# A change to a kernel

A Trainium2 kernel in raw Bass. Each change is traced through the code before it is run; then its result is given, and at the end why.

## The inputs

From the reference program:

~~~python
kernel_name = 'mk_xattn_ffn_d2_seqx_r8_a2c2e6'
~~~

The reference program's inputs, by name, type and shape:

~~~text
x: float32 [4, 256, 128]
ctx_1024: float32 [4, 256, 128]
mask_BxSxS2_ik1: int32 [4, 256, 256]
L0_xattn_wq: float32 [128, 128]
L0_xattn_bq: float32 [128]
L0_xattn_wk: float32 [128, 128]
L0_xattn_bk: float32 [128]
L0_xattn_wv: float32 [128, 128]
L0_xattn_bv: float32 [128]
L0_xattn_wo: float32 [128, 128]
L0_xattn_bo: float32 [128]
L0_xattn_pos_bias: float32 [256, 256]
L0_xattn_gamma: float32 [128]
L0_xattn_beta: float32 [128]
L0_xattn_w1: float32 [128, 512]
L0_xattn_b1: float32 [512]
L0_xattn_w2: float32 [512, 128]
L0_xattn_b2: float32 [128]
L0_ffn_w_gate: float32 [512, 128]
L0_ffn_w_up: float32 [512, 128]
L0_ffn_w_down: float32 [128, 512]
L1_xattn_Wq: float32 [128, 128]
L1_xattn_bq: float32 [128]
L1_xattn_Wk: float32 [128, 128]
L1_xattn_bk: float32 [128]
L1_xattn_Wv: float32 [128, 128]
L1_xattn_bv: float32 [128]
L1_xattn_Wo: float32 [128, 128]
L1_xattn_bo: float32 [128]
L1_ffn_w_red: float32 [128, 16]
L1_ffn_wg: float32 [8, 16]
L1_ffn_W1: float32 [8, 128, 256]
L1_ffn_b1: float32 [8, 256]
L1_ffn_W2: float32 [8, 256, 128]
L1_ffn_b2: float32 [8, 128]
~~~

## The kernel

This version passes the check below. Parts that the changes do not touch are left out, as marked.

~~~python
from contextlib import ExitStack
import concourse.bass as bass
import numpy as np
from concourse import mybir
F32, F16, BF16 = mybir.dt.float32, mybir.dt.float16, mybir.dt.bfloat16
I32, U32 = mybir.dt.int32, mybir.dt.uint32
ACT = mybir.ActivationFunctionType
ALU = mybir.AluOpType
AX = mybir.AxisListType
P = 128
B, T, D = 4, 256, 128
TILES = T // P
WINDOW = 32
HID = 512
HC = HID // P
NH, DK = 16, 8
PRING = 8
KRING = 4
QUADS = NH // 4
NE, EH, NG = 8, 256, 16
EC = EH // P
EPS = 1e-5
MAGIC = 12582912.0
# ... lines 24 to 30 stand in the diff
        ("wo1", D), ("m1", NE * EH), ("m2", EC * NE * D)]
SEG = {}
NW = 0
for _name, _n in SEGS:
    SEG[_name] = (NW, NW + _n)
    NW += _n
BSEGS = [("qkv", 3 * D), ("bo", D), ("b1", HID), ("b2", D), ("bq", QUADS * P), ("bv", D), ("bo1", D)]
BSEG = {}
NB = 0
for _name, _n in BSEGS:
    BSEG[_name] = (NB, NB + _n)
    NB += _n
NBC = NB // P
LO_ROW = 32
CSEGS = [("ident", P), ("esel", NBC), ("lo_b", 1), ("iota", 2 * NE), ("lo_q", 1), ("lo_k", 1), ("lo_2", 1), ("lo_16", 1), ("sel", P),
         ("band", 2 * T), ("cols", 3), ("parity", 2), ("wredT", P), ("wgT", NE)]
CSEG = {}
NC_ = 0
for _name, _n in CSEGS:
    CSEG[_name] = (NC_, NC_ + _n)
    NC_ += _n
LN_IN, LN_A, LN_OUT, LN_FFN, LN_ATT, LN_MOE = range(6)
NLN = 6
SEL_ROW = 32
R_IN, R_A, R_ATT = range(3)
NMR_TURN = {LN_FFN: 0, LN_MOE: 1}
T_EMB, T_Y, T_A, T_QUANT, T_QUERY, T_TAIL = range(6)
C_EMB, C_Y, C_A, C_QUERY, C_TAIL = range(5)
def nth(stage, b):
    return stage * B + b + 1
def nth_norm(ln, b):
    if ln in (LN_OUT, LN_FFN):
        return nth(LN_OUT, 0) + 4 * (b // 2) + 2 * (ln - LN_OUT) + b % 2
    return nth(ln, b)
ROOTS = [(LN_IN, (0,)), (LN_IN, (1,)), (LN_IN, (2,)), (LN_IN, (3,)), (LN_A, (0,)), (LN_A, (1,)), (LN_A, (2, 3)),
         (LN_OUT, (0, 1)), (LN_FFN, (0, 1)), (LN_OUT, (2, 3)), (LN_FFN, (2, 3)),
         (LN_ATT, (0, 1)), (LN_ATT, (2, 3)),
         (LN_MOE, (0,)), (LN_MOE, (1,)), (LN_MOE, (2,)), (LN_MOE, (3,))]
def nth_root(ln, b):
    return 1 + [b in bs and of == ln for of, bs in ROOTS].index(True)
def nth_shift(ln, b):
    return b // 2 + 1 if ln == LN_FFN else B // 2 + b + 1
MAXIMA = ["row 0", "row 1", "gate 0", "row 2", "row 3", "gate 1", "gate 2", "gate 3", "gate 4", "gate 5", "gate 6", "gate 7"]
def nth_max(kind, n):
    return MAXIMA.index(f"{kind} {n}") + 1
def nth_scale(b, row):
    return B // 2 + b + 1 if row else b // 2 + 1
def nth_of_tail(stage, b, moe):
    return stage * B + 2 * b + (2 if moe else 1)
TAIL_START = 22
TAIL_STEPS = (0, 2, 4, 6, 10, 13, 15)
TAIL_ROWS = 9
POOL_ROOTS = (6, 10)
M1_AT = (3, 4, 5, 6)
M2_AT = (8, 9, 10, 12)
def tail_place(n, k):
    return divmod(4 * n + k - TAIL_START, 4 * QUADS)
def tail_at(n, k):
# ... lines 89 to 95 stand in the diff
ctxT_ready kproj ka_hi ka_ready vproj va_ready kz_ready emb kT_mm kmax kmaxb kdiag kshift ek ekv eb_hi eb_lo numden
ysig y attn_mm hid_mm hid_hi hid_ready ff_mm xb nb x1 amax amaxc ascale q1 q1T_ready gscale gu_mm
silu g q2 q2_act q2T_mm q2T_ready down_mm x2 q_mm qa_hi qa_ready s_mm smax spread shift_mm qb st_mm probs pv oT
pmask masked_h part_y oR_mm oden attn wo1_mm x3 logit_mm top8 topix onehot expsum score wsel ohT_mm ohT oh_mm oh xm_hi xm moe_h
gelu gelu_hi gelu_ready moe_o y_out turned cols_hi cols_ready ln_moments ln_vareps ln_rstd
ln_stats rows_ready rows_act ln_nmr router_step logits
""".split()
def build_program(nc, x, ctx_rows, ctx_cols, mask, consts, pos, gamma, beta, bias, kbias, mbias, ffw, weights, out):
    scope = ExitStack()
    with scope:
        def sb(name, shape, dt=F32):
            return scope.enter_context(nc.sbuf_tensor(name, shape, dt))
        sig = {n: scope.enter_context(nc.semaphore(n)) for n in SIGNALS}
        ps = scope.enter_context(nc.psum_tensor("ps", [P, 8, 512], F32))
        x_in = sb("x_in", [P, B, TILES, D])
        ctx_in = sb("ctx_in", [P, B, TILES, D])
        cst = sb("cst", [P, NC_])
        gamma_b = sb("gamma_b", [P, D])
        beta_b = sb("beta_b", [P, D])
        brow16 = sb("brow16", [P, P], F16)
        esel = sb("esel", [P, NBC], F16)
        kb16 = sb("kb16", [P, QUADS * P], F16)
        mbias16 = sb("mbias16", [P, EH + D + 2 * D], F16)
        out_bias = mbias16[:, EH + D:EH + 3 * D]
        wf = sb("wf", [P, HID + SEG["m1"][0]])
        stage = sb("stage", [P, NE * EH])
        stage2 = sb("stage2", [P, NE * EH])
        bias_in = sb("bias_in", [2 * LO_ROW, P])
        bias_h = sb("bias_h", [2 * LO_ROW, P], F16)
        kb_in = sb("kb_in", [2, QUADS * P])
        kb_h = sb("kb_h", [2, QUADS * P], F16)
        mask_in = wf[:, 0:B * TILES * T].bitcast(I32).rearrange("p (b t n) -> p b t n", b=B, t=TILES)
        w16 = sb("w16", [P, 2, NW], F16)
        ffw16 = sb("ffw16", [P, 3, HID], F16)
        ident = cst[:, CSEG["ident"][0]:CSEG["ident"][1]]
        id16 = sb("id16", [P, P], F16)
        idbig = sb("idbig", [P, P], BF16)
        ones32 = sb("ones32", [P, P])
        ones16 = sb("ones16", [P, T], F16)
        all_masked = sb("all_masked", [P, 2])
        mask_sums = sb("mask_sums", [P, 4])
        silu_junk = sb("silu_junk", [P, 1])
        halfs = sb("halfs", [P, 2 * NE])
        roots = sb("roots", [P, NE])
        minus_ones = sb("minus_ones", [P, NE])
        def c(name, rows=P):
            a, b_ = CSEG[name]
            return cst[0:rows, a:b_]
        def wf32(name):
            a, b_ = SEG[name]
            if name in ("m1", "m2"):
                return stage[:, :] if name == "m1" else stage2[:, :]
# ... lines 148 to 151 left out
        def chosen(name, k, n):
            at = BSEG[name][0] // P + k
            return esel[:, at:at + 1].to_broadcast([P, n])
# ... lines 155 to 165 left out
        mbias_in = taken(gate_pt, at, EH + D, 2 * NE)
        at += EH + D
        mbias_h = taken(gate_pt, at, (EH + D) // 2, 2 * NE).bitcast(F16)
# ... lines 169 to 179 left out
        wgsq = sb("wgsq", [NG, NE])
        wnorm = sb("wnorm", [P, 5, NE])
        router = sb("router", [P, NE])
        logits = sb("logits", [P, B, TILES, NE])
        router16 = sb("router16", [P, 2, NE], F16)
# ... lines 185 to 209 left out
        half = B * TILES * 2 * D
        eb = eb_oT[:, 0:half].rearrange("p (b t n) -> p b t n", b=B, t=TILES)
        oT = eb_oT[:, :].rearrange("p (b q n) -> p b q n", b=B, q=QUADS)
        ffw_in = eb_oT[:, half:half + 3 * HID].rearrange("p (k n) -> p k n", k=3)
# ... lines 214 to 218 left out
        eb16 = hid_xm[:, 0:2 * half].rearrange("p (a b t n) -> p a b t n", a=2, b=B, t=TILES)
        qh = eb_oT[:, 0:half].bitcast(F16).rearrange("p (b h n) -> p b h n", b=B, h=QUADS)
# ... lines 221 to 223 left out
        oh = half_b[:, :].rearrange("p (a e n) -> p a e n", a=2, e=NE)
# ... lines 225 to 228 left out
        xm_mem = (wf[:, 0:NE * T], stage[:, :])
        xm = [m.bitcast(F16).rearrange("p (a e n) -> p a e n", a=2, e=NE) for m in xm_mem]
# ... lines 231 to 237 left out
        colmask = colmask.rearrange("p b n -> p (b n)").bitcast(BF16).rearrange("p (b n) -> p b n", b=B)
        amax = sb("amax", [P, B, 4, TILES])
        fac = sb("fac", [P, B, 3, TILES])
        qd_mem = sb("qd_mem", [P, B * P])
        kdiag = qd_mem[:, :].rearrange("p (b n) -> p b n", b=B)
        qT = qd_mem[:, :].bitcast(F16).rearrange("p (b n) -> p b n", b=B)
        kz = taken(gate_pt, PRING * TILES * T, KRING * 4 * T // 2).bitcast(F16).rearrange(
            "p (r h n) -> p r h n", r=KRING, h=4)
        mx = sb("mx", [P, B, NH, TILES])
        spread = sb("spread", [P, 2, TILES, P], F16)
        qb = sb("qb", [P, 2, T], F16)
        oden = sb("oden", [P, B, TILES, NH])
        top8 = sb("top8", [P, B, TILES, 8])
        topix = sb("topix", [P, B, TILES, 8], U32)
        ntop = sb("ntop", [P, B, TILES])
        onehot = sb("onehot", [P, B, TILES, 2 * NE], F16)
        ejunk = sb("ejunk", [P, B, TILES, NE])
        esum = sb("esum", [P, B, TILES])
        score = sb("score", [P, B, TILES])
        parity = sb("parity", [P, B, TILES, 2])
        wsel = sb("wsel", [P, B, TILES, 2])
        ohT = sb("ohT", [P, B, T], F16)
        def bank(b, k):
            return ps[:, 2 * b + k, :]
        def score_bank(u):
            return ps[:, u % 2, :]
        def tail_bank(b):
            return ps[:, 7 if b < B - 1 else 6, :]
        def pair(b):
            return ps[:, 2 * b:2 * b + 2, :]
        block = scope.enter_context(nc.Block())
        @block.sync
        def _(sp):
            for b in range(B):
                sp.dma_start(x_in[:, b], x[b]).then_inc(sig[f"l_x{b}"], 16)
            sp.dma_start(wf32("qkv"), weights[:, SEG["qkv"][0]:SEG["qkv"][1]]).then_inc(sig["l_qkv"], 16)
            sp.dma_start(posw[:, :, :], pos).then_inc(sig["l_pos"], 16)
            sp.dma_start(cst[:, CSEG["iota"][0]:], consts[:, CSEG["iota"][0]:]).then_inc(sig["l_cst"], 16)
            sp.dma_start(wf32("wo"), weights[:, SEG["wo"][0]:SEG["wo"][1]]).then_inc(sig["l_wo"], 16)
            sp.dma_start(ffw_in[:, :, :], ffw).then_inc(sig["l_ffw"], 16)
            sp.dma_start(gamma_b[:, :], gamma.partition_broadcast(P)).then_inc(sig["l_gb"], 16)
            sp.dma_start(beta_b[:, :], beta.partition_broadcast(P)).then_inc(sig["l_gb"], 16)
            for name in ("w1", "w2"):
                a, z = SEG[name]
                sp.dma_start(wf32(name), weights[:, a:z]).then_inc(sig["l_" + name], 16)
            sp.dma_start(kb_in[:, :], kbias).then_inc(sig["l_mbias"], 16)
            sp.dma_start(mbias_in[:, :], mbias).then_inc(sig["l_mbias"], 16)
            sp.dma_start(ctxT_in, ctx_cols).then_inc(sig["l_ctxT"], 16)
            for name in ("wk", "wv", "wq", "wo1", "m1", "m2"):
                a, z = SEG[name]
                sp.dma_start(wf32(name), weights[:, a:z]).then_inc(sig["l_" + name], 16)
            sp.wait_ge(sig["qkv_lo"], 1)
# ... lines 290 to 295 stand in the diff
            sp.wait_ge(sig["l_out"], 16 * B)
        @block.gpsimd
        def _(pool):
            nc.gpsimd.memset(ones32[:, :], 1.0)
            nc.gpsimd.memset(ones16[:, :], 1.0)
            nc.gpsimd.memset(halfs[:, :], -0.5)
            nc.gpsimd.memset(minus_ones[:, :], -1.0)
            nc.gpsimd.memset(all_masked[:, 0:1], -(T - 1) * BIG)
            nc.gpsimd.memset(all_masked[:, 1:2], -(T - 1) * 4 * BIG)
            nc.gpsimd.memset(roots[:, :], 0.5).then_inc(sig["ones_ready"], 1)
            nc.gpsimd.memset(ones_cols[:, :, :], 0.0).then_inc(sig["cols_zero"], 1)
            pool.wait_ge(sig["cols_zero"], 1)
            nc.gpsimd.memset(ones_cols[0:2, :, :], 1.0)
            nc.gpsimd.memset(mbias16[:, :], 0.0)
            nc.gpsimd.memset(ohT[:, :, :], 0.0).then_inc(sig["cols_zero"], 1)
            def rstd_of(ln, *bs):
                cols = slice(bs[0], bs[-1] + 1)
                pool.wait_ge(sig["ln_moments"], nth_norm(ln, bs[-1]))
                if ln == LN_MOE:
                    nc.gpsimd.tensor_scalar(nmean[:, ln, bs[0], :], moments[:, ln, bs[0], :, 0], -1.0, 0.0, ALU.mult, ALU.add)
                nc.gpsimd.tensor_scalar(vareps[:, ln, cols, :], moments[:, ln, cols, :, 1], EPS, 1.0, ALU.add,
                                        ALU.mult).then_inc(sig["ln_vareps"], 1)
                pool.wait_ge(sig["ln_vareps"], nth_root(ln, bs[0]))
                nc.gpsimd.tensor_tensor(rstd[:, ln, cols, :].rearrange("p b t -> p (b t)"),
                                        vareps[:, ln, cols, :].rearrange("p b t -> p (b t)"),
                                        halfs[:, 0:len(bs) * TILES], ALU.pow).then_inc(sig["ln_rstd"], 1)
            def rows_shift(ln, b):
                pool.wait_ge(sig["ln_rstd"], nth_root(ln, b))
                nc.gpsimd.tensor_tensor(nmr[:, ln, b, :], nmean[:, ln, b, :], rstd[:, ln, b, :], ALU.mult)\
                    .then_inc(sig["ln_nmr"], 1)
            def split_lo(name, n):
                a, z = SEG[name]
                pool.wait_ge(sig["w_hi"], n)
                nc.gpsimd.tensor_tensor(w16[:, 1, a:z], wf32(name), w16[:, 0, a:z], ALU.subtract)\
                    .then_inc(sig["w_lo_pool"], 1)
            def split_lo_quarter(name, n, quarter):
                a, z = SEG[name]
                step = (z - a) // 4
                cols = slice(quarter * step, (quarter + 1) * step)
                pool.wait_ge(sig["w_hi"], n)
                nc.gpsimd.tensor_tensor(w16[:, 1, a:z][:, cols], wf32(name)[:, cols], w16[:, 0, a:z][:, cols], ALU.subtract)\
                    .then_inc(sig["w_lo_pool"], 1)
            for b in range(B):
                rstd_of(LN_IN, b)
            pool.wait_ge(sig["l_cst"], 16)
            nc.gpsimd.tensor_tensor(wgsq[:, :], c("wgT", NG), c("wgT", NG), ALU.mult).then_inc(sig["wgsq"], 1)
            for b in range(B):
                pool.wait_ge(sig["eb_hi"], b + 1)
                nc.gpsimd.tensor_tensor(eb16[:, 1, b], eb[:, b], eb16[:, 0, b], ALU.subtract).then_inc(sig["eb_lo"], 1)
            def gated(b):
                pool.wait_ge(sig["ysig"], b + 1)
                nc.gpsimd.tensor_tensor(y[:, b], th[:, b], rden[:, b], ALU.mult).then_inc(sig["y"], 1)
# ... lines 348 to 386 left out
            for b in range(B):
                ins = nc.gpsimd.tensor_tensor(resmask[:, b], resmask[:, b], colmask[:, b].unsqueeze(1).to_broadcast(
# ... lines 389 to 416 left out
            def shift_rows(n):
                b, quad = divmod(n, QUADS)
                pool.wait_ge(sig["smax"], 4 * n + 4)
                if n >= 2:
                    pool.wait_ge(sig["shift_mm"], n - 1)
                for t in range(TILES):
                    ins = nc.gpsimd.tensor_scalar(
                        spread[:, n % 2, t].rearrange("p (g r) -> p g r", g=4)[:, :, 28:32],
                        mx[:, b, 4 * quad:4 * quad + 4, t:t + 1].to_broadcast([P, 4, 4]),
# ... lines 426 to 463 left out
        def _(act):
            nc_act = nc.scalar.activation
            act.dma_start(ctx_in[:, 0], ctx_rows[:, 0]).then_inc(sig["l_c0"], 16)
            act.dma_start(bias_in[:, :], bias).then_inc(sig["l_bias"], 16)
            act.dma_start(cst[:, 0:CSEG["iota"][0]], consts[:, 0:CSEG["iota"][0]]).then_inc(sig["l_id"], 16)
# ... lines 469 to 499 left out
            act.wait_ge(sig["l_ffw"], 16)
# ... lines 501 to 512 left out
            act.wait_ge(sig["l_mbias"], 32)
# ... lines 514 to 520 left out
            act.wait_ge(sig["l_ctxT"], 16)
# ... lines 522 to 606 left out
            gate(4)
            gate(5)
            round_gated(0)
            round_gated(1)
            gate(6)
            gate(7)
            gated_columns(0)
            gated_columns(1)
            round_gated(2)
            round_gated(3)
            gated_columns(2)
            gated_columns(3)
            key_hi(0, 1)
            act.wait_ge(sig["resmask"], 2)
            query_columns(0)
            query_columns(1)
            for b in range(1, B):
                key_hi(b, 1)
            split_hi("m2")
            query_columns(2)
            query_columns(3)
            for b in range(B):
                act.wait_ge(sig["q_mm"], b + 1)
                nc_act(qh[:, b].rearrange("p h n -> p (h n)"), pair(b).rearrange("p a n -> p (a n)"), ACT.Copy)\
                    .then_inc(sig["qa_hi"], 1)
            def out_copy(m):
                act.wait_ge(sig["pv"], 2 * m + 2)
                b, half = divmod(m, 2)
                nc_act(oT[:, b, 2 * half:2 * half + 2].rearrange("p h n -> p (h n)"), ps[:, 4 + m % 2, :], ACT.Copy)\
                    .then_inc(sig["oT"], 1)
            def tail_rows(b):
                act_rows(LN_MOE, b, lambda t: x3[:, b, t])
            def tail_act(b, step):
                tb = tail_bank(b)
                if step == 2:
                    act.wait_ge(sig["turned"], nth_of_tail(T_TAIL, b, False))
                    nc_act(colsY[:, 0, b], tb[:, 0:T], ACT.Copy).then_inc(sig["cols_hi"], 1)
                if step == 4:
                    act.wait_ge(sig["turned"], nth_of_tail(T_TAIL, b, True))
                    nc_act(colsN[:, 0, b], tb[:, 0:T], ACT.Copy).then_inc(sig["cols_hi"], 1)
                if step == 6:
                    act.wait_ge(sig["topix"], b + 1)
                    for t in range(TILES):
                        ins = nc_act(ejunk[:, b, t], logits[:, b, t], ACT.Exp, bias=ntop[:, b, t:t + 1],
                                     accum_out=esum[:, b, t:t + 1])
                    ins.then_inc(sig["expsum"], 1)
                    act.wait_ge(sig["ohT_mm"], b + 1)
                    nc_act(ohT[0:2 * NE, b], tb[0:2 * NE, 0:T], ACT.Copy).then_inc(sig["ohT"], 1)
            def shifted_query(n):
                act.wait_ge(sig["shift_mm"], n + 1)
                if n >= 2:
                    act.wait_ge(sig["st_mm"], 4 * (n - 1))
# ... lines 659 to 668 stand in the diff
                for k in range(4):
                    head = 4 * n + k
                    if k == 2 and n + 1 < B * QUADS:
                        shifted_query(n + 1)
                    act.wait_ge(sig["st_mm"], head + 1)
                    if head >= PRING:
                        act.wait_ge(sig["pv"], (head - PRING) // 4 + 1)
                    nc_act(pt[:, head % PRING].rearrange("p t n -> p (t n)"), ps[:, 2 + head % 2, :], ACT.Exp,
                           scale=DK ** -0.5).then_inc(sig["probs"], 1)
                    if tail_at(n, k):
# ... lines 679 to 686 stand in the diff
            def gelu(b):
                act.wait_ge(sig["moe_h"], b + 1)
                nc_act(gelu32[:, b].rearrange("p c n -> p (c n)"), bank(b, 0), ACT.Gelu).then_inc(sig["gelu"], 1)
                act.wait_ge(sig["gelu"], b + 1)
                nc_act(gelu16[:, 0, b], gelu32[:, b], ACT.Copy).then_inc(sig["gelu_hi"], 1)
            tail_act(2, 4)
            tail_act(2, 6)
            tail_act(3, 2)
            onehot_copy(2, 0)
            gelu(0)
            onehot_copy(2, 1)
            gelu(1)
            tail_rows(3)
            tail_act(3, 4)
            tail_act(3, 6)
            onehot_copy(3, 0)
            onehot_copy(3, 1)
            gelu(2)
            gelu(3)
        @block.vector
        def _(dve):
            V = nc.vector
            def ln_stats(ln, b, src):
                for t in range(TILES):
                    ins = V.bn_stats(stats[:, ln, b, t], src(t))
                ins.then_inc(sig["ln_stats"], 1)
            def ln_moments(ln, b):
                dve.wait_ge(sig["ln_stats"], nth_norm(ln, b))
                for t in range(TILES):
                    ins = V.bn_aggr(moments[:, ln, b, t], stats[:, ln, b, t])
                ins.then_inc(sig["ln_moments"], 1)
            def ln_rows(ln, b, src):
                dve.wait_ge(sig["ln_rstd"], nth_root(ln, b))
                for t in range(TILES):
                    ins = V.tensor_scalar(rows[:, b, t], src(t), moments[:, ln, b, t, 0:1], rstd[:, ln, b, t:t + 1],
                                          ALU.subtract, ALU.mult)
                ins.then_inc(sig["rows_ready"], 1)
            def lo_part(dst, src, hi, done):
                V.tensor_tensor(dst, src, hi, ALU.subtract).then_inc(sig[done], 1)
            def split_lo(name, n):
                a, z = SEG[name]
                dve.wait_ge(sig["w_hi"], n)
                lo_part(w16[:, 1, a:z], wf32(name), w16[:, 0, a:z], "w_lo")
            V.memset(brow16[:, :].bitcast(F32), 0.0)
            V.memset(kb16[:, :].bitcast(F32), 0.0).then_inc(sig["bias_split"], 1)
            def biases():
                dve.wait_ge(sig["l_bias"], 16)
                V.tensor_copy(bias_h[:, :], bias_in[:, :]).then_inc(sig["bias_split"], 1)
                dve.wait_ge(sig["l_id"], 16)
                V.tensor_copy(esel[:, :], c("esel"))
                dve.wait_ge(sig["bias_split"], 2)
                V.scalar_tensor_tensor(brow16[0:2 * LO_ROW, :], bias_h[:, :], c("lo_b", 2 * LO_ROW), bias_in[:, :], ALU.mult,
# ... lines 739 to 789 left out
            dve.wait_ge(sig["l_pos"], 16)
            dve.wait_ge(sig["l_cst"], 16)
# ... lines 792 to 810 left out
            V.tensor_copy(kb16[SEL_ROW:SEL_ROW + 1, :].rearrange("p (k n) -> p k n", k=QUADS),
                          c("sel")[SEL_ROW:SEL_ROW + 1].unsqueeze(1).to_broadcast([1, QUADS, P])).then_inc(sig["id_ready"], 1)
# ... lines 813 to 822 left out
            V.tensor_copy(wnorm[:, 0:2], bank(3, 1)[:, T + NE:T + 3 * NE].rearrange("p (a n) -> p a n", a=2))
# ... lines 824 to 843 left out
            dve.wait_ge(sig["l_gb"], 32)
            dve.wait_ge(sig["rows_ready"], nth(R_IN, B - 1))
            V.tensor_tensor(xb[:, :, :, :].rearrange("p b t n -> p (b t) n"), x_in[:, :, :, :].rearrange("p b t n -> p (b t) n"),
                            beta_b[:, :].unsqueeze(1).to_broadcast([P, B * TILES, D]), ALU.add).then_inc(sig["xb"], 1)
# ... lines 848 to 899 left out
            def row_scales(first):
                two = slice(first, first + 2)
                quant_scale(two, 0, nth_max("row", first + 1))
                V.tensor_tensor(fac[:, two, 0:2, :], amax[:, two, 0:1, :].to_broadcast([P, 2, 2, TILES]),
                                mean[:, 0:2].unsqueeze(1).unsqueeze(3).to_broadcast([P, 2, 2, TILES]), ALU.mult)\
# ... lines 905 to 922 left out
            dve.wait_ge(sig["l_mask"], 16)
# ... lines 924 to 933 left out
            V.scalar_tensor_tensor(mbias16[0:2 * NE, 0:EH + D], mbias_h[:, :], c("lo_16", 2 * NE), mbias_in[:, :], ALU.mult, ALU.add)\
# ... lines 935 to 950 left out
            for j in range(2):
                V.tensor_scalar(out_bias[0:2 * NE, j * D:(j + 1) * D], mbias16[0:2 * NE, EH:EH + D],
                                c("parity")[0:2 * NE, j:j + 1], None, ALU.mult).then_inc(sig["mbias_ready"], 1)
# ... lines 954 to 1033 left out
            def head_max(n, i):
                b, quad = divmod(n, QUADS)
                t, pair_of = divmod(i, 2)
                head = 4 * quad + 2 * pair_of
                dve.wait_ge(sig["s_mm"], 4 * n + i + 1)
                V.tensor_reduce(mx[:, b, head:head + 2, t], score_bank(4 * n + i).rearrange("p (h n) -> p h n", h=2),
                                AX.X, ALU.max).then_inc(sig["smax"], 1)
            query_lo(0)
            query_lo(1)
            for k in range(4):
                head_max(0, k)
                if k == 1:
                    query_lo(2)
            query_lo(3)
            for k in range(4):
                head_max(1, k)
            def tail_dve(b, step):
                tb = tail_bank(b)
                if step < TILES:
                    heads = tb.rearrange("p (h r) -> p h r", h=NH)
                    dve.wait_ge(sig["oR_mm"], TILES * b + step + 1)
                    V.reciprocal(oden[:, b, step], heads[:, :, DK]).then_inc(sig["oden"], 1)
                    dve.wait_ge(sig["oden"], TILES * b + step + 1)
                    V.tensor_tensor(attn[:, b, step].rearrange("p (h k) -> p h k", h=NH), heads[:, :, 0:DK],
                                    oden[:, b, step].unsqueeze(2).to_broadcast([P, NH, DK]), ALU.mult)\
                        .then_inc(sig["attn"], 1)
                if step == 2:
                    dve.wait_ge(sig["cols_hi"], nth_of_tail(C_TAIL, b, False))
                    lo_part(colsY[:, 1, b], tb[:, 0:T], colsY[:, 0, b], "cols_ready")
                if step == 3:
                    dve.wait_ge(sig["wo1_mm"], b + 1)
                    V.tensor_tensor(x3[:, b].rearrange("p t n -> p (t n)"), tb[:, 0:T],
                                    x2[:, b].rearrange("p t n -> p (t n)"), ALU.add).then_inc(sig["x3"], 1)
                    dve.wait_ge(sig["x3"], b + 1)
                    ln_stats(LN_MOE, b, lambda t: x3[:, b, t])
                    ln_moments(LN_MOE, b)
                if step == 4:
                    dve.wait_ge(sig["cols_hi"], nth_of_tail(C_TAIL, b, True))
                    lo_part(colsN[:, 1, b], tb[:, 0:T], colsN[:, 0, b], "cols_ready")
                if step == 5:
                    dve.wait_ge(sig["logit_mm"], b + 1)
                    V.tensor_copy(logits[:, b], tb[:, 0:TILES * NE].rearrange("p (t e) -> p t e", t=TILES))\
                        .then_inc(sig["logits"], 1)
                    dve.wait_ge(sig["logits"], b + 1)
                    for t in range(TILES):
                        ins = V.max(top8[:, b, t], logits[:, b, t])
                    ins.then_inc(sig["top8"], 1)
                    dve.wait_ge(sig["top8"], b + 1)
                    V.tensor_scalar(ntop[:, b], top8[:, b, :, 0], -1.0, None, ALU.mult)
                    for t in range(TILES):
                        ins = V.max_index(topix[:, b, t], top8[:, b, t], logits[:, b, t])
                    ins.then_inc(sig["topix"], 1)
                    dve.wait_ge(sig["topix"], b + 1)
                    for t in range(TILES):
# ... lines 1088 to 1094 stand in the diff
                    V.tensor_tensor(xm[b % 2][:, part], oh[:, b % 2],
                                    colsN[:, part, b].unsqueeze(1).to_broadcast([P, NE, T]), ALU.mult)\
                        .then_inc(sig["xm" if part else "xm_hi"], 1)
            for n in range(B * QUADS):
                for k in range(4):
                    if n + 2 < B * QUADS:
                        head_max(n + 2, k)
                    now, before = tail_at(n, k), tail_at(*divmod(4 * n + k - 1, 4))
                    if now and now[1] not in (2, 4):
                        tail_dve(*now)
                    if before and before[1] in (2, 4):
                        tail_dve(*before)
                    if (n, k) == (B * QUADS - 1, 0):
                        masked_tokens(0)
            def gates(b):
                dve.wait_ge(sig["expsum"], b + 1)
                V.reciprocal(score[:, b], esum[:, b]).then_inc(sig["score"], 1)
                dve.wait_ge(sig["onehot"], b + 1)
                V.tensor_reduce(parity[:, b], onehot[:, b, :, 0:NE].rearrange("p t (g j) -> p t j g", j=2), AX.X,
                                ALU.add).then_inc(sig["score"], 1)
                dve.wait_ge(sig["score"], 2 * b + 2)
                V.tensor_tensor(wsel[:, b], parity[:, b], score[:, b].unsqueeze(2).to_broadcast([P, TILES, 2]), ALU.mult)\
                    .then_inc(sig["wsel"], 1)
            def gelu_lo(b):
# ... lines 1119 to 1125 stand in the diff
                dve.wait_ge(sig["pmask"], b + 1)
                if b == 0:
                    dve.wait_ge(sig["pv"], B * QUADS)
                if b >= 2:
                    dve.wait_ge(sig["moe_o"], TILES * (b - 1))
                for part in range(2):
                    if part:
                        dve.wait_ge(sig["gelu_ready"], b + 1)
                    V.tensor_tensor(gm[:, b % 2, part],
                                    gelu16[:, part, b].unsqueeze(1).to_broadcast([P, PAIRS, EC, T]),
                                    pm[:, b].unsqueeze(2).to_broadcast([P, PAIRS, EC, T]), ALU.mult)\
                        .then_inc(sig["masked_h"], 1)
            def finish(b):
                dve.wait_ge(sig["wsel"], b + 1)
                dve.wait_ge(sig["moe_o"], TILES * (b + 1))
                for t in range(TILES):
                    V.scalar_tensor_tensor(y0[:, b, t], bank(b, 1)[:, t * 2 * D:t * 2 * D + D], wsel[:, b, t, 0:1],
                                           x3[:, b, t], ALU.mult, ALU.add).then_inc(sig["part_y"], 1)
                    dve.wait_ge(sig["part_y"], TILES * b + t + 1)
                    V.scalar_tensor_tensor(res[:, b, t], bank(b, 1)[:, t * 2 * D + D:(t + 1) * 2 * D], wsel[:, b, t, 1:2],
                                           y0[:, b, t], ALU.mult, ALU.add).then_inc(sig["y_out"], 1)
            tail_dve(2, 4)
            masked_tokens(1)
            tail_dve(3, 0)
            tail_dve(2, 5)
            tail_dve(3, 1)
            pair_masks(0)
            pair_masks(1)
            gates(0)
            gates(1)
            tail_dve(3, 2)
            tail_dve(3, 3)
            gelu_lo(0)
            masked_hidden(0)
            masked_tokens(2)
            pair_masks(2)
            tail_dve(3, 4)
            tail_dve(3, 5)
            gelu_lo(1)
            masked_hidden(1)
            masked_tokens(3)
            pair_masks(3)
            gates(2)
            gates(3)
            finish(0)
            gelu_lo(2)
            masked_hidden(2)
            finish(1)
            gelu_lo(3)
            masked_hidden(3)
            finish(2)
            finish(3)
        @block.tensor
        def _(pe):
# ... lines 1180 to 1191 left out
            pe.wait_ge(sig["l_id"], 16)
# ... lines 1193 to 1253 left out
            mm(bank(3, 1)[:, T + NE:T + 2 * NE], c("wredT", NG), c("wgT", NG), True, True)
            mm(bank(3, 1)[:, T + 2 * NE:T + 3 * NE], ones32[0:NG, :], wgsq[:, :], True, True)
# ... lines 1256 to 1412 left out
            def scores(n, i, masked):
# ... lines 1414 to 1419 left out
                if 4 * n + i >= 2:
                    pe.wait_ge(sig["smax"], 4 * n + i - 1)
# ... lines 1422 to 1456 left out
                    pe.wait_ge(sig["probs"], 4 * n + 4)
                    if m >= 2 and n % 2 == 0:
                        pe.wait_ge(sig["oT"], m - 1)
                for k in range(4):
                    ins = mm(ps[32 * k:32 * k + 32, 4 + m % 2, (n % 2) * T:(n % 2 + 1) * T],
                             va[:, b, t, 4 * quad + k], pt[:, (4 * n + k) % PRING, t], t == 0, t == TILES - 1)
                if t == TILES - 1:
                    ins.then_inc(sig["pv"], 1)
            def tail_step(b, step):
                tb = tail_bank(b)
                if step < TILES:
                    pe.wait_ge(sig["oT"], 2 * b + 2)
                    if step == 0 and 1 <= b < B - 1:
                        pe.wait_ge(sig["ohT"], b)
                    if step == 0 and b == B - 1:
                        pe.wait_ge(sig["qb"], B * QUADS)
                    if step:
                        pe.wait_ge(sig["attn"], TILES * b + step)
                    for k in range(QUADS):
                        ins = transposed(tb[:, k * P:(k + 1) * P], oT[:, b, k, step * P:(step + 1) * P])
                    ins.then_inc(sig["oR_mm"], 1)
                if step == 2:
                    pe.wait_ge(sig["attn"], TILES * (b + 1))
                    for t in range(TILES):
                        ins = transposed(tb[:, t * P:(t + 1) * P], attn[:, b, t])
                    ins.then_inc(sig["turned"], 1)
                if step == 3:
                    pe.wait_ge(sig["w_lo_pool"], 6)
                    pe.wait_ge(sig["cols_ready"], nth_of_tail(C_TAIL, b, False))
                    for t in range(TILES):
                        tok = slice(t * P, (t + 1) * P)
                        dst = tb[:, t * D:(t + 1) * D]
                        product(dst, lambda i: colsY[:, i, b, tok], lambda j: w("wo1", j), stop=False)
                        ins = row_bias(dst, "bo1")
                    ins.then_inc(sig["wo1_mm"], 1)
                if step == 4:
                    pe.wait_ge(sig["rows_act"], nth(NMR_TURN[LN_MOE], b))
                    for t in range(TILES):
                        ins = transposed(tb[:, t * P:(t + 1) * P], rows[:, b, t])
                    ins.then_inc(sig["turned"], 1)
                if step == 5:
                    pe.wait_ge(sig["router_ready"], 1)
                    pe.wait_ge(sig["cols_ready"], nth_of_tail(C_TAIL, b, True))
                    for t in range(TILES):
                        tok = slice(t * P, (t + 1) * P)
                        ins = product(tb[:, t * NE:(t + 1) * NE], lambda i: colsN[:, i, b, tok], lambda j: router16[:, j])
                    ins.then_inc(sig["logit_mm"], 1)
                if step == 6:
                    pe.wait_ge(sig["onehot"], b + 1)
                    for t in range(TILES):
                        ins = mm(tb[0:2 * NE, t * P:(t + 1) * P], onehot[:, b, t], id16[:, :], True, True)
                    ins.then_inc(sig["ohT_mm"], 1)
# ... lines 1509 to 1518 stand in the diff
                    pe.wait_ge(sig["ohT"], B)
                for e in range(4):
                    for t in range(TILES):
                        ins = mm(bank(pair_of, e // 2)[:, (e % 2) * T + t * P:(e % 2) * T + (t + 1) * P],
                                 onehot[:, b, t, 4 * half + e:4 * half + e + 1].to_broadcast([P, P]),
                                 id16[:, :], True, True)
                ins.then_inc(sig["oh_mm"], 1)
            def attention(masked):
                for k in range(4):
                    scores(0, k, masked)
                    if k < 2:
                        queries(2 + k)
                for k in range(4):
                    scores(1, k, masked)
                    if k == 1:
                        pe.wait_ge(sig["qa_ready"], B)
                        shift(0)
                for n in range(B * QUADS):
                    for k in range(4):
                        shifted_scores(n, k, masked)
                        if n + 2 < B * QUADS:
                            scores(n + 2, k, masked)
                        if k == 1 and n + 1 < B * QUADS:
# ... lines 1542 to 1549 stand in the diff
                    weighted_values(B * QUADS - 1, t)
            for b in range(2):
                queries(b)
            pe.wait_ge(sig["resmask"], 2)
            with pe.If(general > 0):
                attention(True)
            with pe.Else():
                attention(False)
            def hidden(b, k):
# ... lines 1559 to 1565 stand in the diff
                for e in range(NE):
                    product(dst, lambda i: w("m1", i)[:, e * EH + k * P:e * EH + (k + 1) * P],
                            lambda j: xm[b % 2][:, j, e], start=e == 0, stop=False)
                ins = mm(dst, mbias16[:, k * P:(k + 1) * P], ohT[:, b], False, True)
                if k == EC - 1:
                    ins.then_inc(sig["moe_h"], 1)
            def outputs(b, t):
                tok = slice(t * P, (t + 1) * P)
                dst = bank(b, 1)[:, t * 2 * D:(t + 1) * 2 * D]
                pe.wait_ge(sig["masked_h"], 2 * b + 2)
                mm(dst, ohT[:, b, tok], out_bias, True, False)
                for g in range(PAIRS):
                    for k in range(EC):
                        col = (k * NE + 2 * g) * D
                        ins = product(dst, lambda i: gm[:, b % 2, i, g, k, tok], lambda j: w("m2", j)[:, col:col + 2 * D],
                                      start=False, stop=g == PAIRS - 1 and k == EC - 1)
                ins.then_inc(sig["moe_o"], 1)
            tail_step(2, 4)
            pe.wait_ge(sig["w_lo_pool"], 10)
            pe.wait_ge(sig["mbias_ready"], 4)
            pe.wait_ge(sig["ohT"], 1)
            tail_step(3, 0)
            hidden(0, 0)
            tail_step(2, 5)
            tail_step(3, 1)
            hidden(0, 1)
            tail_step(2, 6)
            tail_step(3, 2)
            onehot_columns(2, 0)
            hidden(1, 0)
            tail_step(3, 3)
            onehot_columns(2, 1)
            hidden(1, 1)
            pe.wait_ge(sig["w_lo_pool"], 14)
            outputs(0, 0)
            tail_step(3, 4)
            hidden(2, 0)
            tail_step(3, 5)
            outputs(0, 1)
            tail_step(3, 6)
            onehot_columns(3, 0)
            hidden(2, 1)
            onehot_columns(3, 1)
            outputs(1, 0)
            outputs(1, 1)
            hidden(3, 0)
            hidden(3, 1)
            for b in range(2, B):
                for t in range(TILES):
                    outputs(b, t)
def kernel(x, ctx_1024, mask_BxSxS2_ik1, L0_xattn_wq, L0_xattn_bq, L0_xattn_wk, L0_xattn_bk, L0_xattn_wv, L0_xattn_bv,
           L0_xattn_wo, L0_xattn_bo, L0_xattn_pos_bias, L0_xattn_gamma, L0_xattn_beta, L0_xattn_w1, L0_xattn_b1,
# ... lines 1618 to 1636 left out
    consts[:, CSEG["iota"][0]:CSEG["iota"][1]] = np.tile(np.arange(NE), 2)
# ... lines 1638 to 1643 left out
    consts[:, CSEG["lo_16"][0]] = np.where((row >= NE) & (row < 2 * NE), -1.0, 0.0)
# ... lines 1645 to 1669 left out
    weights = np.ascontiguousarray(np.concatenate([
# ... lines 1671 to 1673 left out
        np.asarray(L1_ffn_W1).transpose(1, 0, 2).reshape(P, NE * EH),
        np.asarray(L1_ffn_W2).reshape(NE, EC, P, D).transpose(2, 1, 0, 3).reshape(P, EC * NE * D)], 1))
# ... lines 1676 to 1687 left out
~~~

## The check

Each version is built for the chip and then run in the instruction-level simulator with its race detector on. The run must end, and the outputs must be finite and agree with the reference within bounds. A version can fail by a data race, a semaphore race, a deadlock, NaN or inf, wrong values, a read of memory that it has not written, or a refusal by the build. The simulator fills memory that was never written with NaN and refuses most reads of bytes that still belong to an earlier tile.

## Change 1, to the kernel above

~~~diff
--- before.py
+++ after.py
@@ -24,7 +24,7 @@
 BIG = 61440.0
 GU_ORDER = [(pair + i, t) for pair in range(0, B, 2) for t in range(TILES) for i in range(2)]
 ONEHOT_PAIRS = (0, 0, 2, 3)
-ONEHOT_AT = {(QUADS * B - 2, 0): (0, 0), (QUADS * B - 2, 2): (0, 1), (QUADS * B - 1, 0): (1, 0), (QUADS * B - 1, 2): (1, 1)}
+SPREAD_BY_DMA = 2
 PAIRS = NE // 2
 PASSES = ((0, 0), (0, 1), (1, 0))
 SEGS = [("qkv", 3 * D), ("wo", D), ("w1", HID), ("w2", HID), ("wk", QUADS * P), ("wv", D), ("wq", QUADS * P),
@@ -89,7 +89,7 @@
     b, place = tail_place(n, k)
     return (b, TAIL_STEPS.index(place)) if 0 <= b < B - 1 and place in TAIL_STEPS else None
 SIGNALS = """
-l_x0 l_x1 l_x2 l_x3 l_c0 l_c1 l_c2 l_c3 l_id l_cst l_pos l_gb l_bias l_mbias l_ctxT l_mask l_ffw l_out l_qkv l_wo l_w1 l_w2 l_wk
+l_oh l_x0 l_x1 l_x2 l_x3 l_c0 l_c1 l_c2 l_c3 l_id l_cst l_pos l_gb l_bias l_mbias l_ctxT l_mask l_ffw l_out l_qkv l_wo l_w1 l_w2 l_wk
 l_wv l_wq l_wo1 l_m1 l_m2 ones_ready id_ready bias_split cols_zero qkv_lo mbias_hi mbias_ready zeros_ready w_hi w_lo
 w_lo_pool absum means_ready meanc ffscale ffw_r ffw_c ffw_ready kscale pos_masked pos_max ew_done ewT_mm ewT_hi
 ewT_ready wgsq router_ready mask_ind count_mm colmask resmask flag_ready ctxT_hi
@@ -290,6 +290,13 @@
             sp.wait_ge(sig["w_lo"], 1)
             sp.wait_ge(sig["w_lo_pool"], 2)
             sp.dma_start(mask_in, mask).then_inc(sig["l_mask"], 16)
+            for b in range(SPREAD_BY_DMA):
+                sp.wait_ge(sig["ohT"], b + 1)
+                if b:
+                    sp.wait_ge(sig["l_oh"], 16 * NE * b)
+                for e in range(NE):
+                    sp.dma_start(oh[:, b, e].unsqueeze(1),
+                                 ohT[e:e + 1, b].unsqueeze(1).to_broadcast([1, P, T])).then_inc(sig["l_oh"], 16)
             for b in range(B):
                 sp.wait_ge(sig["y_out"], TILES * (b + 1))
                 sp.dma_start(out[b], res[:, b]).then_inc(sig["l_out"], 16)
@@ -659,10 +666,9 @@
                 nc_act(qb[:, n % 2], ps[:, 6, 0:T], ACT.Copy).then_inc(sig["qb"], 1)
             shifted_query(0)
             def onehot_copy(b, half):
-                act.wait_ge(sig["oh_mm"], 2 * b + half + 1)
-                if b >= 2:
-                    act.wait_ge(sig["xm"], b - 1)
-                    act.wait_ge(sig["pmask"], b - 1)
+                act.wait_ge(sig["oh_mm"], 2 * (b - SPREAD_BY_DMA) + half + 1)
+                act.wait_ge(sig["xm"], b - 1)
+                act.wait_ge(sig["pmask"], b - 1)
                 nc_act(oh[:, b % 2, 4 * half:4 * half + 4].rearrange("p e n -> p (e n)"),
                        pair(ONEHOT_PAIRS[b]).rearrange("p a n -> p (a n)"), ACT.Copy).then_inc(sig["oh"], 1)
             for n in range(B * QUADS):
@@ -679,8 +685,6 @@
                         tail_act(*tail_at(n, k))
                     if 0 <= tail_place(n, k)[0] < B - 1 and tail_place(n, k)[1] == TAIL_ROWS:
                         tail_rows(tail_place(n, k)[0])
-                    if (n, k) in ONEHOT_AT:
-                        onehot_copy(*ONEHOT_AT[n, k])
                 if n >= 2 and n % 2 == 0:
                     out_copy(n // 2 - 1)
             out_copy(B * QUADS // 2 - 1)
@@ -1088,7 +1092,10 @@
                         ins = V.tensor_scalar(onehot[:, b, t], c("iota"), topix[:, b, t, 0:1], None, ALU.is_equal)
                     ins.then_inc(sig["onehot"], 1)
             def masked_tokens(b):
-                dve.wait_ge(sig["oh"], 2 * b + 2)
+                if b < SPREAD_BY_DMA:
+                    dve.wait_ge(sig["l_oh"], 16 * NE * (b + 1))
+                else:
+                    dve.wait_ge(sig["oh"], 2 * (b - SPREAD_BY_DMA) + 2)
                 if b >= 2:
                     dve.wait_ge(sig["moe_h"], b - 1)
                 for part in range(2):
@@ -1119,7 +1126,10 @@
                 dve.wait_ge(sig["gelu_hi"], b + 1)
                 lo_part(gelu16[:, 1, b], gelu32[:, b], gelu16[:, 0, b], "gelu_ready")
             def pair_masks(b):
-                dve.wait_ge(sig["oh"], 2 * b + 2)
+                if b < SPREAD_BY_DMA:
+                    dve.wait_ge(sig["l_oh"], 16 * NE * (b + 1))
+                else:
+                    dve.wait_ge(sig["oh"], 2 * (b - SPREAD_BY_DMA) + 2)
                 two = oh[:, b % 2].rearrange("p (g j) n -> p g j n", j=2)
                 V.tensor_tensor(pm[:, b], two[:, :, 0], two[:, :, 1], ALU.add).then_inc(sig["pmask"], 1)
             def masked_hidden(b):
@@ -1509,10 +1519,8 @@
             def onehot_columns(b, half):
                 pair_of = ONEHOT_PAIRS[b]
                 pe.wait_ge(sig["onehot"], b + 1)
-                if half or b == 1:
-                    pe.wait_ge(sig["oh"], 2 * b + half)
-                elif b == 0:
-                    pe.wait_ge(sig["smax"], 4 * B * QUADS)
+                if half:
+                    pe.wait_ge(sig["oh"], 2 * (b - SPREAD_BY_DMA) + half)
                 elif b == 2:
                     pe.wait_ge(sig["oT"], 2 * B)
                 else:
@@ -1542,8 +1550,6 @@
                             shift(n + 1)
                         if tail_at(n, k):
                             tail_step(*tail_at(n, k))
-                        if (n, k) in ONEHOT_AT:
-                            onehot_columns(*ONEHOT_AT[n, k])
                         if k % 2 == 1 and n >= 1:
                             weighted_values(n - 1, k // 2)
                 for t in range(TILES):
@@ -1559,7 +1565,7 @@
                 pe.wait_ge(sig["xm"], b + 1)
                 if k == 0:
                     if b == 0:
-                        pe.wait_ge(sig["oh"], 4)
+                        pe.wait_ge(sig["smax"], 4 * B * QUADS)
                     if b == 1:
                         pe.wait_ge(sig["probs"], 4 * B * QUADS)
                 dst = bank(b, 0)[:, k * T:(k + 1) * T]
~~~

### Trace

1. The diff in order.
- Constants: `ONEHOT_AT` goes, `SPREAD_BY_DMA = 2` comes.
- `SIGNALS` gains `l_oh`.
- SP: after the mask load, 16 DMAs go from rows 0..7 of `ohT` into `oh[:, b, e]`, b = 0, 1.
- ACT `onehot_copy`: `oh_mm` is renumbered, and the `xm` and `pmask` waits become unconditional. The calls in the loop go.
- DVE `masked_tokens` and `pair_masks`: they wait on `l_oh` for b < 2, else on a renumbered `oh`.
- PE `onehot_columns`: waits renumbered, the `smax` branch and the loop calls removed.
- PE `hidden(0, 0)`: `oh >= 4` becomes `smax >= 64`.

2. Are the copied values the same? The old path took `onehot[:, b, t, e]` broadcast as the stationary operand against `id16`. That gives every output row m the value onehot[token n, e]. The new source is `ohT[0:2 * NE, b]`, filled from `mm(tb[0:2 * NE, ...], onehot[:, b, t], id16)`, so row e, column n is onehot[n, e]. `c("iota")` is arange(8) twice, so rows 0..7 are the experts. The DMA repeats row e in all 128 partitions. Both sides are F16 with 0 or 1, and no cast occurs.

3. Is the DMA legal? The source is [1,T], then [1,1,T], then [1,128,256]: dim 0 has one partition, the next has step 0, the last is contiguous. No later dim steps a partition. The destination is [128,1,256] with partitions on dim 0. Both hold 32768 elements in the same order (repeat or partition outer, n inner). The DMA page of the Trainium skill lets a source repeat and forbids only a destination that names an element twice, and here each is named once. The slowest non-unit dim is 128 on both sides, so 16 engines take part. The shapes differ as tuples, (128,1,256) against (1,128,256). Whether the builder compares tuples or counts is not printed, and the Trainium skill does not say. This stays a residual risk.

4. Source readiness. The SP waits `ohT >= b + 1`. Only `nc_act(ohT[0:2 * NE, b], ...)` increments it, with b in order 0, 1, 2, 3. Place 15 of b = 0 is 4n+k = 37, so (9, 1); b = 1 is 53, so (13, 1). Later ACT writes hit `ohT[:, 2]` and `ohT[:, 3]`, disjoint bytes. PE only reads `ohT`. The pool's memset was finished before the ACT copies under the existing order.

5. Counting `l_oh`. Eight DMAs of 16 give 128 for b = 0. The SP then waits `l_oh >= 128` before the next eight, which end at 256. DVE waits 128 for b = 0 and 256 for b = 1. Could partial completions of b = 1 fill the count for b = 0? No: `sp.wait_ge(sig["l_oh"], 16 * NE * b)` holds them back. Each wait equals the full sum of its own batch and those before it, so it means that their data has all landed.

6. Does the earlier write disturb `oh`'s memory? `oh` is `half_b`, and its allocation and other views are in lines left out. Formerly a=0 was written at n = 14 and a=1 at n = 15; now they are written after (9, 1) and (13, 1). A prior tenant read between those points would race. Buffers used per batch through the whole loop, such as va, would already have clashed with the old write at (15, 2), which preceded the last scores. The printed lines name no tenant with such a lifetime; nothing more can be decided here.

7. Reuse of `oh[:, b % 2]` for b = 2, 3. `onehot_copy(2, .)` waits `xm >= 1` and `pmask >= 1`, and b = 3 waits for 2 and 2. These are the completions of `masked_tokens(0)`/`pair_masks(0)` and of those for 1. DVE had waited `l_oh`, so the DMA writes are ordered before the ACT writes too.

8. Renumbering. `oh_mm` now gets (2,0)=1, (2,1)=2, (3,0)=3, (3,1)=4, and `onehot_copy` waits 1, 2, 3, 4. `oh` gets the same four. PE half 1 waits `oh >= 1` for b = 2 and `>= 3` for b = 3, the matching half 0 copies. `masked_tokens(2)` and `(3)` wait 2 and 4. All are reachable and exact.

9. PSUM banks. `hidden(0, .)` writes bank 0. Its last users are the score tiles read by `head_max`, 64 `smax` increments in all, and the new wait is `4 * B * QUADS` = 64. The one-hot copy that needed `oh >= 4` no longer uses banks 0 and 1. `outputs(0, .)` writes bank 1 after the same wait. `hidden(1, 0)` keeps `probs >= 64` for banks 2 and 3. `onehot_columns(2, 0)` keeps `oT >= 8` for banks 4 and 5, `hidden(2, .)` waits `xm >= 3`, which now follows `oh >= 2`, and b = 3 keeps `ohT >= B` on banks 6 and 7.

10. What else did the removed `oh` waits order?
- `masked_tokens(0)` writes `xm[0]` over `wf` at (15, 0). The weight splits and mask use precede ACT's (9, 1), which `ohT` carries.
- `masked_tokens(1)` writes `stage`, which the pool reads for m1 up to about n = 6. `tail_dve(2, 4)` comes first and waits for ACT's post-loop copy, which follows `shift_mm` of every n. The shift depends on the pool's spread rows, although the joining wait is in lines left out.
- `pair_masks(0)` comes after `tail_dve(3, 0)`, which needs `oT >= 8`, hence the whole loop.
- `hidden(2, .)` needs `ohT[:, 2]`: PE waits `oh >= 1` in `onehot_columns(2, 1)`, and ACT issued `tail_act(2, 6)` before that copy. ACT is strict FIFO.
- `hidden(1, .)` needs `ohT[:, 1]`: `tail_step(2, 0)` waits `ohT >= 2`. `hidden(0, .)` has its own `ohT >= 1`.

11. Deadlock? SP's waits need only ACT progress to (13, 1). ACT there needs PE, and PE needs DVE at about the same n, while DVE first meets `l_oh` at (15, 0). ACT no longer waits for `oh_mm` in the loop, nor PE for `oh`. After the loop, ACT's `onehot_copy(2, 0)` needs `pmask >= 1`. DVE reaches it through `tail_dve(2, 5)` and `tail_dve(3, 1)`, served by PE's `tail_step`s; PE's `hidden(0, 0)` before them needs `xm >= 1`, from (15, 0). ACT's `tail_act(2, 6)` needs PE's `tail_step(2, 6)`, after `hidden(0, 1)`. No cycle. SP's output DMAs start only after `y_out`, so the new waits block nothing.

12. Weighing. No certain fault was found. The riskiest new access is the DMA write to `oh[:, b, e]`. `l_oh >= 16 * NE * (b + 1)` closes it towards DVE, and the `xm` and `pmask` waits close it towards ACT. What remains is an unseen tenant of `half_b` and the builder's view of the two shapes. The forecast is a pass.

Verdict before the run: it passes the check (chance of passing: 80 in 100).

### Result

The version passed the check.

## Why change 1 passed

A near version failed with a semaphore race:

~~~text
SemaphoreRace: DVE (I-1703) waits for semaphore $100 l_oh >= 128, which can be met by SP (I-79) (incremented it to 16), SP (I-80) (incremented it to 32), SP (I-81) (incremented it to 48), SP (I-82) (incremented it to 64), SP (I-83) (incremented it to 80), SP (I-84) (incremented it to 96), SP (I-85) (incremented it to 112), SP (I-86) (incremented it to 128) and also by SP (I-88) (incremented it to 144), SP (I-89) (incremented it to 160), SP (I-90) (incremented it to 176), SP (I-91) (incremented it to 192), SP (I-92) (incremented it to 208), SP (I-93) (incremented it to 224), SP (I-94) (incremented it to 240), SP (I-95) (incremented it to 256): on hardware the wait may pass after either.
~~~

From that version to this one:

~~~diff
--- before.py
+++ after.py
@@ -293,4 +293,6 @@
             for b in range(SPREAD_BY_DMA):
                 sp.wait_ge(sig["ohT"], b + 1)
+                if b:
+                    sp.wait_ge(sig["l_oh"], 16 * NE * b)
                 for e in range(NE):
                     sp.dma_start(oh[:, b, e].unsqueeze(1),
~~~

The place most easily broken is the shared semaphore `l_oh`. The SP issues eight DMAs for b = 0, adding 8 × 16 = 128, and eight more for b = 1, ending at 256. `masked_tokens(0)` waits for `16 * NE * (b + 1)`, that is 128.

In the near version nothing kept the second eight behind the completion of the first. `sp.wait_ge(sig["ohT"], b + 1)` orders a batch only after its source, not after the earlier DMAs. The message names SP I-79 to I-86, which reach 128, and also I-88 to I-95, which reach 144 to 256, as able to meet the `l_oh >= 128` wait.

The line `sp.wait_ge(sig["l_oh"], 16 * NE * b)` under `if b:` holds the b = 1 DMAs until all 128 have arrived. The wait for 128 then has one set of increments that can meet it. The wait for 256 is the full total.

The checker's rule, from the message, is that a wait must not be meetable by increments it did not count, unless these are ordered after the wait or after the increments it counted. The DMA page of the Trainium skill gives the hardware ground: DMAs are not completed in issue order, and with two in flight on one semaphore the later one's early engine increments can fill the count while the earlier data is missing. Whether the near version would read stale `oh` bytes on a chip was not run.

The trace in hindsight. The forecast was right. Step 5 decided it: 128 for b = 0, 256 for b = 1, and the SP's own `l_oh` wait holding the second batch back, which is the line the near version lacks. Recounted: `ohT` copies at (9, 1) and (13, 1), `smax` 64, four `oh_mm` and four `oh` increments. Step 3's doubt about (128,1,256) against (1,128,256) is settled: the build accepted it. Step 6 rested on left-out lines about `half_b`; the pass shows that the race detector found no conflicting tenant. Step 10's claim that the pool reads m1 "up to about n = 6", and its link from the shift to the pool, also rested on left-out lines.

To carry over. When several batches of DMAs count on one semaphore and a consumer waits for the first batch's total, check that the next batch is issued only after that total has arrived, as by a wait of the issuing queue, or after the consumer's wait; a wait on the next batch's source need not do this.
